# A change to a kernel

A Trainium2 kernel in raw Bass. Each change is traced through the code before it is run; then its result is given, and at the end why.

## The inputs

From the reference program:

~~~python
kernel_name = 'mk_dlrm_tower_d1_rec_r8_8ad175'
~~~

The reference program's inputs, by name, type and shape:

~~~text
dense_ctx: float32 [1024, 16]
ids: int32 [1024, 39]
tbl_0: float32 [12500, 16]
tbl_1: float32 [125000, 16]
tbl_2: float32 [125000, 16]
tbl_3: float32 [1250, 16]
tbl_4: float32 [1250, 16]
tbl_5: float32 [1250, 16]
tbl_6: float32 [1250, 16]
tbl_7: float32 [1250, 16]
tbl_8: float32 [12500, 16]
tbl_9: float32 [125000, 16]
tbl_10: float32 [12500, 16]
tbl_11: float32 [12500, 16]
tbl_12: float32 [1250, 16]
tbl_13: float32 [1000, 16]
tbl_14: float32 [1250, 16]
tbl_15: float32 [12500, 16]
tbl_16: float32 [12500, 16]
tbl_17: float32 [125000, 16]
tbl_18: float32 [125000, 16]
tbl_19: float32 [125000, 16]
tbl_20: float32 [1000, 16]
tbl_21: float32 [1000, 16]
tbl_22: float32 [125000, 16]
tbl_23: float32 [1250, 16]
tbl_24: float32 [125000, 16]
tbl_25: float32 [1000, 16]
tbl_26: float32 [12500, 16]
tbl_27: float32 [125000, 16]
tbl_28: float32 [125000, 16]
tbl_29: float32 [125000, 16]
tbl_30: float32 [125000, 16]
tbl_31: float32 [1250, 16]
tbl_32: float32 [1250, 16]
tbl_33: float32 [1250, 16]
tbl_34: float32 [1000, 16]
tbl_35: float32 [1250, 16]
tbl_36: float32 [1250, 16]
tbl_37: float32 [125000, 16]
tbl_38: float32 [125000, 16]
W_top1: float32 [400, 512]
b_top1: float32 [512]
W_top2: float32 [512, 256]
b_top2: float32 [256]
W_top3: float32 [256, 1]
L0_rec_f0: float32 [1521, 128]
L0_rec_f1: float32 [4992, 128]
L0_rec_f2: float32 [4992, 128]
~~~

## The kernel

This version passes the check below. Parts that the changes do not touch are left out, as marked.

~~~python
from contextlib import ExitStack
import concourse.bass as bass
from concourse import mybir
F32 = mybir.dt.float32
F32R = mybir.dt.float32r
I32 = mybir.dt.int32
ALU = mybir.AluOpType
ACT = mybir.ActivationFunctionType
AX = mybir.AxisListType
P = 128
B, NF, D = 1024, 39, 16
M = 128
BT = B // P
QG = 4
GB = P // QG
GN = GB * D
JT = GN // P
TB = P // D
TPB = QG * JT
NG = QG * BT
NT = TPB * BT
FC = NF + 1
SHIFTS = NF // 2 + 1
BLK = P // NF
K0 = -(-SHIFTS // BLK)
K0_ROWS = [NF * sum(k + K0 * j < SHIFTS for j in range(BLK)) for k in range(K0)]
SEL = BLK * NF
SEQ = SEL + K0 - 1
ROW_PARTS = [(0, NF), (NF, NF), (2 * NF, NF), (SEL, SEQ - SEL)]
RING = 3
CH = 10
CH_F = [range(4 * c, min(4 * c + 4, NF)) for c in range(CH)]
UNITS = CH // 2
UB = 3
SCALED_UNITS = (0, 2, 4)
SCALED = tuple(c for c in range(CH) if c // 2 in SCALED_UNITS)
NSC = len(SCALED)
SUM_SLOT = 3
R0, FUSE2, FUSE3, R1, JOIN, FUSE6, FUSE7, MERGE, R2 = 1, 2, 6, 10, 11, 12, 16, 20, 21
NST = 21
FREED = {0: R0, 1: R0, 2: FUSE2 + 3, 3: FUSE3 + 3, 4: R1, 5: R1, 6: FUSE6 + 3, 7: FUSE7 + 3, 8: R2, 9: R2}
SLOTS = JT * CH
AT_SUM = [12 + 3 * k for k in range(K0)]
AT_G = 5
AT_X = 2
AT_SCALARS = SLOTS - 1
L2_PARTS = 3
L2_F = NF // L2_PARTS
L2_SLICES = [range(0, 4), range(4, 7), range(7, 10), range(10, 13)]
EARLY = 16
FIRST_EARLY = 4
AHEAD = 10
# ... lines 53 to 55 left out
        bt, q = divmod(g, QG)
# ... lines 57 to 68 left out
        bt, q = divmod(g, QG)
# ... lines 70 to 78 left out
def mlp_in_group(g):
    bt, q = divmod(g, QG)
    if q == 0 and bt >= 2:
        return bt - 2
    return BT - 2 if g == NG - 1 else None
def mlp_tile(g):
    return 0 if g % QG == 0 else 1
S_USE = small_bank_uses()
C_USE = sum_bank_uses()
X_BEFORE = {u: sum(v[0] == "x" and S_USE[v] < n for v in S_USE) for u, n in S_USE.items()}
S_BEFORE = {u: n - X_BEFORE[u] for u, n in S_USE.items()}
def gathers_in_tile(t):
    if t < TPB - AHEAD:
        n, tiles = NF - EARLY, TPB - AHEAD
        return 1, range(EARLY + n * t // tiles, EARLY + n * (t + 1) // tiles)
    step, u = divmod(t + AHEAD, TPB)
    u, tiles = u - 2, TPB - 2
    if step + 1 >= BT or u < 0:
        return None
    return step + 1, range(NF * u // tiles, NF * (u + 1) // tiles)
def build(nc, dense, ids, tables, w1, b1, w2, b2, w3, f0, f1, f2, out):
    ctx = ExitStack()
    with ctx:
        def sb(name, shape, dt=F32):
            return ctx.enter_context(nc.sbuf_tensor(name, shape, dt))
        def ps(name, cols=512):
            return ctx.enter_context(nc.psum_tensor(name, [P, cols], F32))
        def sem(name):
            return ctx.enter_context(nc.semaphore(name))
        f1_high = sb("f1_high", [P, NF, M], F32R)
        f1_low = sb("f1_low", [P, NF, M], F32R)
        f2_sb = sb("f2_sb", [P, NF, M])
        f0_sum = sb("f0_sum", [SEL, K0, M])
        w1_sb = sb("w1_sb", [P, 3, 512])
        w1_dense = sb("w1_dense", [D, 512])
        w2_sb = sb("w2_sb", [P, 4, 256])
        w3_sb = sb("w3_sb", [P, 2])
        b1_sb = sb("b1_sb", [P, 4])
        b2_sb = sb("b2_sb", [P, 2])
# ... lines 118 to 120 left out
        rows = sb("rows", [P, NF * D])
        rows_seq = sb("rows_seq", [P, D, SEQ])
        x_seq = sb("x_seq", [SEQ, 2, P, D])
        base = sb("base", [SEL, 2, GN])
        shifted = sb("shifted", [SEL, K0 - 1, GN])
        pairs = sb("pairs", [SEL, RING, GN])
        cur0_high = sb("cur0_high", [P, 2, GN], F32R)
        cur0_low = sb("cur0_low", [P, 2, GN], F32R)
        x_col = sb("x_col", [P, QG, JT, FC])
        sum_a = sb("sum_a", [P, 2, M])
        sum_b = sb("sum_b", [P, 2, M])
        part = sb("part", [P, 2, M])
        cur1 = sb("cur1", [P, 2, M])
        x_block = sb("x_block", [P, 2, JT, TB * FC])
        G = sb("G", [P, 2 * FC * P])
        f1_raw = G[:, 0:NF * M]
        f0_mirror = G[0:SEL, FC * P:FC * P + K0 * M].rearrange("p (k m) -> p k m", m=M)
        dense_sb = G[:, FC * P + K0 * M:FC * P + K0 * M + BT * D].rearrange("p (t c) -> p t c", t=BT)
        z0, z2 = sb("z0", [P, 3 * P]), sb("z2", [P, P])
        z_dense = sb("z_dense", [D, B])
        h1 = sb("h1", [P, 4, P])
        h2 = sb("h2", [P, 2, P])
        y = sb("y", [1, B])
        Y = ps("Y", 2 * UB * 512)
        S = ps("S")
        C = ps("C")
        ids_in = sem("ids_in")
        gathered = sem("gathered")
        consts_made, block_ready, ones_set = sem("consts_made"), sem("block_ready"), sem("ones_set")
        mirror_zero, f0_in, f0_ready = sem("mirror_zero"), sem("f0_in"), sem("f0_ready")
        f1_in, f1_high_ready, f1_ready = [sem(f"f1_in{i}") for i in range(3)], sem("f1_high_ready"), sem("f1_ready")
        f2_in, dense_in, mlp_in = sem("f2_in"), sem("dense_in"), sem("mlp_in")
        dense_filled, dense_read = sem("dense_filled"), sem("dense_read")
        first_filled, first_read, rest_read = sem("first_filled"), sem("first_read"), sem("rest_read")
        first_rows, rows_taken, x_read = sem("first_rows"), sem("rows_taken"), sem("x_read")
        based = [sem("based_even"), sem("based_odd")]
        copied = [sem(f"copied{k}") for k in range(1, K0)]
        pool_copied = sem("pool_copied")
        first_pairs, pairs_ready = sem("first_pairs"), sem("pairs_ready")
        cur0_summed, cur0_high_ready, cur0_ready = sem("cur0_summed"), sem("cur0_high_ready"), sem("cur0_ready")
        c_read = sem("c_read")
        y_filled, scaled, acc_steps = sem("y_filled"), sem("scaled"), sem("acc_steps")
        s_filled, s_read, block_made = sem("s_filled"), sem("s_read"), sem("block_made")
        l2_filled = sem("l2_filled")
        m1_filled, m2_filled, m3_filled, y_ready = sem("m1_filled"), sem("m2_filled"), sem("m3_filled"), sem("y_ready")
        t1_filled, t1_read, t2_filled, t2_read, t3_filled = (
            sem("t1_filled"), sem("t1_read"), sem("t2_filled"), sem("t2_read"), sem("t3_filled"))
        y_out = sem("y_out")
        f1_cuts = [13, 26, 39]
        def f0_pieces():
            for k in range(K0):
                for p0 in range(0, K0_ROWS[k], NF):
                    a = [(f - K0 * (p0 // NF)) % NF for f in range(NF)]
                    b = [(f + k) % NF for f in range(NF)]
                    for mirror in (False, True)[:1 + (b != a)]:
                        src = [NF * v + u if mirror else NF * u + v for u, v in zip(a, b)]
                        cuts = [0] + [f for f in range(1, NF) if src[f] - src[f - 1] != NF + 1] + [NF]
                        for lo, hi in zip(cuts, cuts[1:]):
                            yield mirror, k, p0 + lo, hi - lo, src[lo], NF + 1
        pieces = list(f0_pieces())
        def load_f0(eng, mirrored):
            for mirror, k, p0, n, first, step in pieces:
                if mirror == mirrored:
                    dst = (f0_mirror if mirror else f0_sum)[p0:p0 + n, k, :]
                    eng.dma_start(dst, f0[first:first + step * (n - 1) + 1:step, :]).then_inc(f0_in, 16)
        def bank(t, c):
            b = 2 * ((UNITS * t + c // 2) % UB) + c % 2
            return Y[:, 512 * b:512 * (b + 1)]
        def unit(t, u):
            b = 2 * ((UNITS * t + u) % UB)
            return Y[:, 512 * b:512 * (b + 2)].rearrange("p (s m) -> p m s", m=M)
        def x_cols(bt, q):
            return x_seq[:, bt % 2, :, :].rearrange("p b d -> p (b d)")[:, GN * q:GN * (q + 1)]
        def g_half(bt):
            return G[:, (bt % 2) * (FC * P):(bt % 2 + 1) * (FC * P)].rearrange("p (f b) -> p f b", b=P)
        by_dim = rows[:].rearrange("p (f d) -> p d f", d=D)
        def row_part(lo, n):
            return rows_seq[:, :, lo:lo + n], by_dim[:, :, 0:n]
        def base_copy(eng, g, j):
            off = -K0 * j % NF
            eng.dma_start(base[j * NF:(j + 1) * NF, g % 2, :], x_cols(*divmod(g, QG))[off:off + NF, :])\
               .then_inc(based[g % 2], 16)
        POOL_COPIES = (5, 6)
        def shift_copy(eng, g, k):
            done = pool_copied if g == 0 and k in POOL_COPIES else copied[k - 1]
            cols = x_cols(*divmod(g, QG))
            r = K0_ROWS[k]
            eng.dma_start(shifted[0:r, k - 1, :], cols[k:k + r, :]).then_inc(done, 16)
        blk = ctx.enter_context(nc.Block())
        @blk.sync
        def _(sp):
            sp.dma_start(ids_sb[:], ids.rearrange("(t p) f -> p t f", p=P)).then_inc(ids_in, 16)
            load_f0(sp, False)
            sp.wait_ge(first_read, 4)
            for j in (0, 1):
                base_copy(sp, 0, j)
            for k in (2, 4):
                shift_copy(sp, 0, k)
            for g in range(1, NG):
                bt, q = divmod(g, QG)
                if bt == 0:
                    sp.wait_ge(rest_read, 4)
                elif q == 0:
                    sp.wait_ge(x_read, JT * bt)
                if g >= 3:
                    sp.wait_ge(pairs_ready, K0 * (g - 2))
                elif g == 2:
                    sp.wait_ge(first_pairs, K0)
                for j in range(BLK):
                    base_copy(sp, g, j)
                for k in range(1, K0):
                    if g >= 2:
                        sp.wait_ge(pairs_ready, K0 * (g - 2) + k + 1)
                    else:
                        sp.wait_ge(first_pairs, k + 1)
                    shift_copy(sp, g, k)
                if g == 1:
                    sp.dma_start(f2_sb[:], f2.rearrange("(f g) m -> g f m", g=M)).then_inc(f2_in, 16)
                    sp.dma_start(w1_sb[:], w1[0:3 * P, :].rearrange("(k p) n -> p k n", p=P)).then_inc(mlp_in, 16)
                    sp.dma_start(w1_dense[:], w1[3 * P:3 * P + D, :]).then_inc(mlp_in, 16)
                    sp.dma_start(w2_sb[:], w2.rearrange("(k p) n -> p k n", p=P)).then_inc(mlp_in, 16)
                    sp.dma_start(b1_sb[:], b1.rearrange("(m p) -> p m", p=P),
                                 allow_slow_non_contiguous=True).then_inc(mlp_in, 16)
                    sp.dma_start(b2_sb[:], b2.rearrange("(m p) -> p m", p=P),
                                 allow_slow_non_contiguous=True).then_inc(mlp_in, 16)
                    sp.dma_start(w3_sb[:], w3.rearrange("(k p) o -> p (k o)", p=P),
                                 allow_slow_non_contiguous=True).then_inc(mlp_in, 16)
            sp.wait_ge(c_read, C_USE["mlp", BT - 2, 2] + 1)
            sp.dma_start(out[0:B - P, :].rearrange("b o -> o b"), y[:, 0:B - P]).then_inc(y_out, 16)
            sp.wait_ge(y_ready, 1)
            sp.dma_start(out[B - P:B, :].rearrange("b o -> o b"), y[:, B - P:B]).then_inc(y_out, 16)
            sp.wait_ge(y_out, 32)
        @blk.gpsimd
        def _(pool):
            pool.memset(ident[:], 0.0).then_inc(consts_made, 1)
            pool.memset(block[:], 1.0).then_inc(consts_made, 1)
            pool.wait_ge(consts_made, 2)
            pool.affine_select(out=ident[:], in_=ident[:], compare_op=ALU.not_equal, fill=1.0, base=0,
                               pattern=[[-1, P]], channel_multiplier=1).then_inc(consts_made, 1)
            pool.affine_select(out=block[:], in_=block[:], compare_op=ALU.is_ge, fill=0.0, base=0,
                               pattern=[[-D, TB]], channel_multiplier=1).then_inc(block_ready, 1)
            pool.wait_ge(block_ready, 1)
            pool.affine_select(out=block[:], in_=block[:], compare_op=ALU.is_ge, fill=0.0, base=D - 1,
                               pattern=[[D, TB]], channel_multiplier=-1).then_inc(block_ready, 1)
            def gather(bt, fs):
                for f in fs:
                    pool.indirect_dma_start(
                        out=rows[:, f * D:(f + 1) * D], out_offset=None, in_=tables[f],
                        in_offset=bass.IndirectOffsetOnAxis(ap=ids_sb[:, bt, f:f + 1], axis=0),
                    ).then_inc(gathered, 16)
            def take_rows(bt, j):
                if j == 0:
                    pool.wait_ge(gathered, 16 * NF * (bt + 1))
                    if bt > 1:
                        pool.wait_ge(s_filled, S_USE["x", bt - 1, JT - 1] + 1)
                    else:
                        pool.wait_ge(first_filled, 4)
                lo, n = ROW_PARTS[j]
                pool.tensor_copy(*row_part(lo, n)).then_inc(rows_taken, 1)
            def spread(g):
                bt, q = divmod(g, QG)
                pool.wait_ge(s_read, S_BEFORE["scalars", g] + 1)
                if g >= 2:
                    pool.wait_ge(s_filled, S_USE["G", JT * (g - 1) - 1] + 1)
                for j in range(JT):
                    ins = pool.tensor_tensor(
                        x_block[:, q % 2, j, :].rearrange("p (b f) -> p b f", b=TB),
                        x_col[:, q, j, :].unsqueeze(1).broadcast_to([P, TB, FC]),
                        block[:].unsqueeze(2).broadcast_to([P, TB, FC]), ALU.mult)
                ins.then_inc(block_made, 1)
            def pair(g, k):
                z = K0 * g + k
                r = K0_ROWS[k]
                pool.wait_ge(cur0_summed, z - RING + 1)
                if k == 0:
                    pool.wait_ge(based[g % 2], 16 * BLK * (g // 2 + 1))
                    shift = x_cols(*divmod(g, QG))[0:r, :]
                else:
                    pool.wait_ge(copied[k - 1], 16 * (g if k in POOL_COPIES else g + 1))
                    shift = shifted[0:r, k - 1, :]
                pool.tensor_tensor(pairs[0:r, z % RING, :], shift, base[0:r, g % 2, :], ALU.mult)\
                    .then_inc(pairs_ready, 1)
            pool.wait_ge(ids_in, 16)
            gather(0, range(NF))
            pool.wait_ge(gathered, 16 * NF)
            pool.tensor_copy(*row_part(2 * NF, NF)).then_inc(first_rows, 1)
            pool.wait_ge(first_rows, 4)
            gather(1, range(FIRST_EARLY))
            pool.wait_ge(first_read, 4)
            for k in POOL_COPIES:
                shift_copy(pool, 0, k)
            gather(1, range(FIRST_EARLY, EARLY))
            pool.wait_ge(ones_set, 1)
            pool.wait_ge(block_ready, 2)
            spread(0)
            for g in range(NG):
                bt, q = divmod(g, QG)
                for j in range(JT):
                    t = JT * g + j
                    now = gathers_in_tile(t)
                    fs = list(now[1]) if now else []
                    if now and now[0] > 1 and now[1][0] == 0:
                        pool.wait_ge(rows_taken, len(ROW_PARTS) * (now[0] - 1))
                    if q == 1 and j >= 2 and bt + 1 < BT:
                        for part in ((0, 1), (2, 3))[j - 2]:
                            take_rows(bt + 1, part)
                    ks = ((0, 1, 2), (3, 4), (5, 6), ())[j] if g + 1 < NG else ()
                    for i in range(max(len(ks), len(fs))):
                        if i < len(ks):
                            pair(g + 1, ks[i])
                        if i < len(fs):
                            gather(now[0], fs[i:i + 1])
                    if j == JT - 1 and g + 1 < NG:
                        spread(g + 1)
        @blk.scalar
        def _(act):
            lo = 0
            for i, hi in enumerate(f1_cuts):
                act.dma_start(f1_raw[:, lo * M:hi * M].rearrange("p (f m) -> p f m", m=M),
                              f1.rearrange("(f g) m -> g f m", g=M)[:, lo:hi, :]).then_inc(f1_in[i], 16)
                lo = hi
            act.dma_start(dense_sb, dense.rearrange("(t p) c -> p t c", p=P)).then_inc(dense_in, 16)
            lo = 0
            for i, hi in enumerate(f1_cuts):
                act.wait_ge(f1_in[i], 16)
                act.activation(f1_high[:, lo:hi, :].rearrange("p f m -> p (f m)"), f1_raw[:, lo * M:hi * M],
                               ACT.Copy).then_inc(f1_high_ready, 1)
                lo = hi
            load_f0(act, True)
            for h in range(2):
                act.wait_ge(dense_filled, h + 1)
                act.activation(z_dense[:, h * 512:(h + 1) * 512], Y[0:D, (4 + h) * 512:(5 + h) * 512],
                               ACT.Copy).then_inc(dense_read, 1)
            act.wait_ge(gathered, 16 * NF)
            act.activation(*row_part(0, NF), ACT.Copy).then_inc(first_rows, 1)
            for i in (0, 2):
                act.wait_ge(first_filled, i + 1)
                act.activation(x_seq[:, 0, 0:GB, 4 * i:4 * i + 4],
                               Y[0:SEQ, 512 * i:512 * (i + 1)].rearrange("p (d b) -> p b d", d=4)[:, 0:GB, :],
                               ACT.Copy).then_inc(first_read, 1)
            act.wait_ge(first_read, 4)
            base_copy(act, 0, 2)
            for k in (1, 3):
                shift_copy(act, 0, k)
            for i in range(4):
                act.activation(x_seq[:, 0, GB:P, 4 * i:4 * i + 4],
                               Y[0:SEQ, 512 * i:512 * (i + 1)].rearrange("p (d b) -> p b d", d=4)[:, GB:P, :],
                               ACT.Copy).then_inc(rest_read, 1)
            def read_transposes(bt, i):
                act.wait_ge(s_filled, S_USE["x", bt, i] + 1)
                act.activation(x_seq[:, bt % 2, :, 4 * i:4 * i + 4],
                               S[0:SEQ, :].rearrange("p (d b) -> p b d", d=4), ACT.Copy).then_inc(x_read, 1)
            def read_scalars(g):
                act.wait_ge(s_filled, S_USE["scalars", g] + 1)
                act.activation(x_col[:, g % QG, :, 0:NF],
                               S[:, 0:JT * 2 * NF].rearrange("p (j f) -> p j f", j=JT)[:, :, 0:NF],
                               ACT.Copy).then_inc(s_read, 1)
            def split_cur0(g):
                act.wait_ge(cur0_summed, K0 * (g + 1))
                act.activation(cur0_high[:, g % 2, :], C[:], ACT.Copy).then_inc(cur0_high_ready, 1)
            def read_g(t):
                act.wait_ge(s_filled, S_USE["G", t] + 1)
                b0 = TB * (t % TPB)
                act.activation(g_half(t // TPB)[:, :, b0:b0 + TB],
                               S[:, 0:TB * FC].rearrange("p (b f) -> p f b", b=TB),
                               ACT.Copy).then_inc(s_read, 1)
            def scale_chunk(t, c):
                act.wait_ge(y_filled, CH * t + c + 1)
                where = bank(t, c)
                for i, f in enumerate(CH_F[c]):
                    ins = act.activation(where[:, i * M:(i + 1) * M], where[:, i * M:(i + 1) * M], ACT.Copy,
                                         scale=x_col[:, t // JT % QG, t % JT, f:f + 1])
                ins.then_inc(scaled, 1)
            def relu1(bt, n):
                act.wait_ge(m1_filled, n)
                for m in range(4):
                    ins = act.activation(h1[:, m, :], C[:, m * P:(m + 1) * P], ACT.Relu, bias=b1_sb[:, m:m + 1])
                ins.then_inc(c_read, 1)
            def relu2(bt, n):
                act.wait_ge(m2_filled, n)
                for m in range(2):
                    ins = act.activation(h2[:, m, :], C[:, m * P:(m + 1) * P], ACT.Relu, bias=b2_sb[:, m:m + 1])
                ins.then_inc(c_read, 1)
            def read_y(bt, n):
                act.wait_ge(m3_filled, n)
                act.activation(y[:, bt * P:(bt + 1) * P], C[0:1, 0:P], ACT.Copy).then_inc(c_read, 1)
            read_scalars(0)
            read_scalars(1)
            split_cur0(0)
            for g in range(NG):
                bt, q = divmod(g, QG)
                mlp = mlp_in_group(g)
                if mlp == 0:
                    act.wait_ge(mlp_in, 96)
                for j in range(JT):
                    t = JT * g + j
                    with_mlp = mlp is not None and j == mlp_tile(g)
                    for c in range(CH):
                        if c in SCALED:
                            scale_chunk(t, c)
                        if c == 1:
                            if q == 2 and bt + 1 < BT:
                                read_transposes(bt + 1, j)
                            if j == JT - 1 and g + 1 < NG:
                                split_cur0(g + 1)
                            if with_mlp:
                                relu1(mlp, mlp + 1)
                        if c == AT_G:
                            if t:
                                read_g(t - 1)
                            if with_mlp:
                                relu2(mlp, mlp + 1)
                    if with_mlp:
                        read_y(mlp, mlp + 1)
                    if j == JT - 1 and g + 2 < NG:
                        read_scalars(g + 2)
            read_g(NT - 1)
            for m in range(4):
                act.wait_ge(t1_filled, m + 1)
                act.activation(h1[:, m, :], Y[:, (2 + m) * 512:(2 + m) * 512 + P], ACT.Relu,
                               bias=b1_sb[:, m:m + 1]).then_inc(t1_read, 1)
            for m in range(2):
                act.wait_ge(t2_filled, m + 1)
                act.activation(h2[:, m, :], Y[:, m * 512:m * 512 + P], ACT.Relu,
                               bias=b2_sb[:, m:m + 1]).then_inc(t2_read, 1)
            act.wait_ge(t3_filled, 1)
            act.activation(y[:, B - P:B], S[0:1, 0:P], ACT.Copy).then_inc(y_ready, 1)
        @blk.vector
        def _(dve):
            dve.memset(f0_mirror[0:NF, 0, :], 0.0).then_inc(mirror_zero, 1)
            dve.memset(x_col[:, :, :, NF:FC], 1.0).then_inc(ones_set, 1)
            dve.wait_ge(f0_in, 16 * len(pieces))
            dve.wait_ge(mirror_zero, 1)
            n = K0 - 1
            dve.tensor_tensor(f0_sum[:, 0:n, :], f0_sum[:, 0:n, :], f0_mirror[:, 0:n, :], ALU.add).then_inc(f0_ready, 1)
            r = K0_ROWS[n]
            dve.tensor_tensor(f0_sum[0:r, n, :], f0_sum[0:r, n, :], f0_mirror[0:r, n, :], ALU.add).then_inc(f0_ready, 1)
            dve.wait_ge(gathered, 16 * NF)
            dve.tensor_copy(*row_part(NF, NF)).then_inc(first_rows, 1)
            dve.tensor_copy(*row_part(SEL, SEQ - SEL)).then_inc(first_rows, 1)
            for i in (1, 3):
                dve.wait_ge(first_filled, i + 1)
                dve.tensor_copy(x_seq[:, 0, 0:GB, 4 * i:4 * i + 4],
# ... lines 464 to 466 left out
            for i, hi in enumerate(f1_cuts):
                dve.wait_ge(f1_high_ready, i + 1)
                dve.tensor_tensor(f1_low[:, lo:hi, :].rearrange("p f m -> p (f m)"), f1_raw[:, lo * M:hi * M],
                                  f1_high[:, lo:hi, :].rearrange("p f m -> p (f m)").bitcast(F32),
                                  ALU.subtract).then_inc(f1_ready, 1)
                lo = hi
            for k in range(K0):
                r = K0_ROWS[k]
                if k >= RING:
                    dve.wait_ge(cur0_summed, k - RING + 1)
                if k == 0:
                    dve.wait_ge(first_read, 4)
                    dve.wait_ge(based[0], 16 * BLK)
                    shift = x_cols(0, 0)[0:r, :]
                else:
                    if k in POOL_COPIES:
                        dve.wait_ge(pool_copied, 16 * len(POOL_COPIES))
                    else:
                        dve.wait_ge(copied[k - 1], 16)
                    shift = shifted[0:r, k - 1, :]
                dve.tensor_tensor(pairs[0:r, k % RING, :], shift, base[0:r, 0, :], ALU.mult).then_inc(first_pairs, 1)
            def split_cur0(g):
                dve.wait_ge(cur0_high_ready, g + 1)
                dve.tensor_tensor(cur0_low[:, g % 2, :], C[:], cur0_high[:, g % 2, :].bitcast(F32),
                                  ALU.subtract).then_inc(cur0_ready, 1)
                dve.tensor_reduce(z0[:, GB * g % (3 * P):GB * g % (3 * P) + GB],
                                  C[:].rearrange("p (b d) -> p b d", d=D), AX.X, ALU.add).then_inc(c_read, 1)
            def layer2_read(bt, part):
                z = z2[:]
                dve.wait_ge(l2_filled, L2_PARTS * bt + part + 1)
                if part == 0:
                    dve.tensor_copy(z, C[:, 0:P]).then_inc(c_read, 1)
                else:
                    dve.wait_ge(c_read, C_USE["l2", bt, part])
                    dve.tensor_tensor(z, C[:, 0:P], z, ALU.add).then_inc(c_read, 1)
            def fuse(t, c, first, starts):
                n0 = NST * t
                q, j = t // JT % QG, t % JT
                dve.wait_ge(y_filled, CH * t + c + 1)
                for i, f in enumerate(CH_F[c]):
                    acc = (sum_a, sum_b)[(i + starts) % 2][:, t % 2, :]
                    src = bank(t, c)[:, i * M:(i + 1) * M]
                    x = x_col[:, q, j, f:f + 1]
                    if c == 2 and i == 1:
                        dve.tensor_scalar(acc, src, x, None, ALU.mult).then_inc(acc_steps, 1)
                    else:
                        before = first + i - 2
                        if c == 2 and i == 0:
                            before = R0
                        if c == 6:
                            before = (FUSE3 + 3, JOIN)[i] if i < 2 else before
                        dve.wait_ge(acc_steps, n0 + before)
                        dve.scalar_tensor_tensor(acc, src, x, acc, ALU.mult, ALU.add).then_inc(acc_steps, 1)
            def tile(t, g, q, j):
                n0 = NST * t
                dve.wait_ge(scaled, NSC * t + 2)
                dve.tensor_reduce(sum_a[:, t % 2, :], unit(t, 0), AX.X, ALU.add).then_inc(acc_steps, 1)
                fuse(t, 2, FUSE2, 0)
                fuse(t, 3, FUSE3, 0)
                if j == 0 and q and g >= QG:
                    layer2_read(g // QG - 1, q - 1)
                if j == JT - 1 and g + 1 < NG:
                    split_cur0(g + 1)
                dve.wait_ge(scaled, NSC * t + 4)
                dve.tensor_reduce(part[:, t % 2, :], unit(t, 2), AX.X, ALU.add).then_inc(acc_steps, 1)
                dve.wait_ge(acc_steps, n0 + R1)
                dve.tensor_tensor(sum_a[:, t % 2, :], sum_a[:, t % 2, :], part[:, t % 2, :], ALU.add)\
                   .then_inc(acc_steps, 1)
                fuse(t, 6, FUSE6, 1)
                fuse(t, 7, FUSE7, 1)
                dve.wait_ge(scaled, NSC * t + 6)
                dve.wait_ge(acc_steps, n0 + FUSE7 + 3)
                dve.tensor_tensor(bank(t, 9)[:, SUM_SLOT * M:], sum_a[:, t % 2, :], sum_b[:, t % 2, :], ALU.add)\
                   .then_inc(acc_steps, 1)
                dve.wait_ge(acc_steps, n0 + MERGE)
                dve.tensor_reduce(cur1[:, t % 2, :], unit(t, 4), AX.X, ALU.add).then_inc(acc_steps, 1)
            split_cur0(0)
            for g in range(NG):
                for j in range(JT):
                    tile(JT * g + j, g, g % QG, j)
            dve.wait_ge(l2_filled, L2_PARTS * (BT - 1) + 1)
            dve.tensor_copy(z2[:], C[:, 0:P]).then_inc(c_read, 1)
        @blk.tensor
        def _(pe):
# ... lines 551 to 557 left out
            def s_free(use):
                if S_BEFORE[use]:
                    pe.wait_ge(s_read, S_BEFORE[use])
                if X_BEFORE[use]:
                    pe.wait_ge(x_read, X_BEFORE[use])
            def transposes(bt, i):
                s_free(("x", bt, i))
                pe.wait_ge(rows_taken, len(ROW_PARTS) * bt)
                for n in range(4):
                    ins = pe.transpose(S[0:SEQ, n * P:(n + 1) * P], rows_seq[:, 4 * i + n, :], ident[:])
                ins.then_inc(s_filled, 1)
            def scalars(g):
                bt, q = divmod(g, QG)
                s_free(("scalars", g))
                if g == 0:
                    pe.wait_ge(first_read, 4)
                elif g < QG:
                    pe.wait_ge(rest_read, 4)
                else:
                    pe.wait_ge(x_read, JT * bt)
                for j in range(JT):
                    ins = pe.transpose(S[:, j * 2 * NF:(j + 1) * 2 * NF],
                                       x_cols(bt, q)[0:2 * NF, j * P:(j + 1) * P], ident[0:2 * NF, 0:2 * NF])
                ins.then_inc(s_filled, 1)
            def cur0_sum(g, k):
                z = K0 * g + k
                if k == 0 and g:
                    pe.wait_ge(c_read, C_USE["sum", g])
                if g:
                    pe.wait_ge(pairs_ready, z - K0 + 1)
                else:
                    pe.wait_ge(first_pairs, k + 1)
                r = K0_ROWS[k]
                pe.matmul(C[:], f0_sum[0:r, k, :], pairs[0:r, z % RING, :],
                          start=k == 0, stop=k == K0 - 1).then_inc(cur0_summed, 1)
            def g_product(t):
                s_free(("G", t))
                pe.wait_ge(acc_steps, NST * (t + 1))
                if t % JT == 0:
                    pe.wait_ge(block_made, t // JT + 1)
                pe.matmul(S[:, 0:TB * FC], cur1[:, t % 2, :], x_block[:, t // JT % 2, t % JT, :],
                          start=True, stop=True).then_inc(s_filled, 1)
            def layer2(bt, fs, first, end):
                half = g_half(bt)
                for f in fs:
                    ins = pe.matmul(C[:, 0:P], f2_sb[:, f, :], half[:, f, :], start=f == first, stop=f == end - 1)
                if fs[-1] == end - 1:
                    ins.then_inc(l2_filled, 1)
            def mlp1(bt, ms):
                cols = slice(P * bt, P * (bt + 1))
                for m in ms:
                    w = slice(m * P, (m + 1) * P)
                    pe.matmul(C[:, w], w1_dense[:, w], z_dense[:, cols], start=True, stop=False)
                    pe.matmul(C[:, w], w1_sb[:, 0, w], z0[:, P * (bt % 3):P * (bt % 3 + 1)], start=False, stop=False)
                    pe.matmul(C[:, w], w1_sb[:, 1, w], g_half(bt)[:, NF, :], start=False, stop=False)
                    ins = pe.matmul(C[:, w], w1_sb[:, 2, w], z2[:], start=False, stop=True)
                if ms[-1] == 3:
                    ins.then_inc(m1_filled, 1)
            def mlp2(bt):
                for m in range(2):
                    for k in range(4):
                        ins = pe.matmul(C[:, m * P:(m + 1) * P], w2_sb[:, k, m * P:(m + 1) * P], h1[:, k, :],
                                        start=k == 0, stop=k == 3)
                ins.then_inc(m2_filled, 1)
            def mlp3(bt):
                for k in range(2):
                    ins = pe.matmul(C[0:1, 0:P], w3_sb[:, k:k + 1], h2[:, k, :], start=k == 0, stop=k == 1)
                ins.then_inc(m3_filled, 1)
            def chunk(t, c):
                v = UNITS * t + c // 2 - UB
                if v >= 0 and (c % 2 == 0 or v % UNITS not in SCALED_UNITS):
                    pe.wait_ge(acc_steps, NST * (v // UNITS) + FREED[2 * (v % UNITS) + c % 2])
                g, j = divmod(t, JT)
                lo, hi = CH_F[c][0], CH_F[c][-1] + 1
# ... lines 632 to 637 left out
                pe.matmul(where, ch, wl, start=False, stop=False)
                pe.matmul(where, cl, wh, start=False, stop=True).then_inc(y_filled, 1)
            pe.wait_ge(first_rows, 4)
            for i in range(4):
                for n in range(4):
                    ins = pe.transpose(Y[0:SEQ, 512 * i + n * P:512 * i + (n + 1) * P], rows_seq[:, 4 * i + n, :], ident[:])
                ins.then_inc(first_filled, 1)
            scalars(0)
            pe.wait_ge(f0_ready, 2)
            for k in range(K0):
                cur0_sum(0, k)
            scalars(1)
            pe.wait_ge(f1_ready, len(f1_cuts))
            pe.wait_ge(dense_read, 2)
            pe.wait_ge(rest_read, 4)
            for g in range(NG):
                bt, q = divmod(g, QG)
                mlp = mlp_in_group(g)
                for s in range(SLOTS):
# ... lines 657 to 664 left out
                    if q and bt and s < len(L2_SLICES):
                        if s == 0:
                            pe.wait_ge(s_read, S_BEFORE["G", TPB * bt - 1] + 1)
                            pe.wait_ge(c_read, C_USE["l2", bt - 1, q - 1])
                        layer2(bt - 1, [L2_F * (q - 1) + f for f in L2_SLICES[s]], L2_F * (q - 1), L2_F * q)
                    if mlp is not None and j == mlp_tile(g):
# ... lines 671 to 691 left out
            def tail1(m, w, z, start, stop):
                return pe.matmul(Y[:, (2 + m) * 512:(2 + m) * 512 + P], w[:, m * P:(m + 1) * P], z,
                                 start=start, stop=stop)
# ... lines 695 to 722 left out
_INS = (["dense_ctx", "ids"] + [f"tbl_{i}" for i in range(39)]
        + ["W_top1", "b_top1", "W_top2", "b_top2", "W_top3", "L0_rec_f0", "L0_rec_f1", "L0_rec_f2"])
def kernel(**inputs):
# ... lines 726 to 731 left out
    for name in _INS:
        a = _np.ascontiguousarray(inputs[name])
        arrays[f"in_{name}_dram"] = a
        args[name] = nc.dram_tensor(f"in_{name}_dram", a.shape, _mybir.dt.from_np(a.dtype), kind="ExternalInput").ap()
    out = nc.dram_tensor("out_0_dram", (B, 1), _mybir.dt.float32, kind="ExternalOutput").ap()
# ... lines 737 to 742 left out
~~~

## The check

Each version is built for the chip and then run in the instruction-level simulator with its race detector on. The run must end, and the outputs must be finite and agree with the reference within bounds. A version can fail by a data race, a semaphore race, a deadlock, NaN or inf, wrong values, a read of memory that it has not written, or a refusal by the build. The simulator fills memory that was never written with NaN and refuses most reads of bytes that still belong to an earlier tile. The race detector takes semaphore waits and drains, with what follows from them, as order. Queue order serves between TensorE's matmuls and transposes, except in the row-tile case below; on another engine it does not order a compute instruction's write after an earlier compute instruction's read, whatever the distance. It also counts as data races, when nothing orders them, two engines on one PSUM bank and 32-partition quadrant, reads included; two matmuls from different row tiles of one tiling mode into one bank and quadrant; and two Pool instructions in which different Q7 cores both read or both write the same 16 partitions, the cores being counted from each operand's start partition. A wait on an engine's compute instruction covers its earlier compute instructions. Most reads of SBUF or PSUM bytes last written under another tensor's name are refused, padding included.

## Change 1, to the kernel above

~~~diff
--- before.py
+++ after.py
@@ -27,7 +27,7 @@
 SEL = BLK * NF
 SEQ = SEL + K0 - 1
 ROW_PARTS = [(0, NF), (NF, NF), (2 * NF, NF), (SEL, SEQ - SEL)]
-RING = 3
+RING = 2
 CH = 10
 CH_F = [range(4 * c, min(4 * c + 4, NF)) for c in range(CH)]
 UNITS = CH // 2
@@ -40,7 +40,8 @@
 NST = 21
 FREED = {0: R0, 1: R0, 2: FUSE2 + 3, 3: FUSE3 + 3, 4: R1, 5: R1, 6: FUSE6 + 3, 7: FUSE7 + 3, 8: R2, 9: R2}
 SLOTS = JT * CH
-AT_SUM = [12 + 3 * k for k in range(K0)]
+AT_SUM = [12, 15, 19, 23, 27, 31, 35]
+AT_ROUND = {(0, 1): 0, (0, 5): 1, (1, 1): 2, (1, 5): 3, (2, 1): 4, (2, 5): 5, (3, 1): 6}
 AT_G = 5
 AT_X = 2
 AT_SCALARS = SLOTS - 1
@@ -108,7 +109,8 @@
         f1_high = sb("f1_high", [P, NF, M], F32R)
         f1_low = sb("f1_low", [P, NF, M], F32R)
         f2_sb = sb("f2_sb", [P, NF, M])
-        f0_sum = sb("f0_sum", [SEL, K0, M])
+        f0_sum = sb("f0_sum", [SEL, K0, M], F32R)
+        f0_low = sb("f0_low", [SEL, K0, M], F32R)
         w1_sb = sb("w1_sb", [P, 3, 512])
         w1_dense = sb("w1_dense", [D, 512])
         w2_sb = sb("w2_sb", [P, 4, 256])
@@ -124,23 +126,26 @@
         base = sb("base", [SEL, 2, GN])
         shifted = sb("shifted", [SEL, K0 - 1, GN])
         pairs = sb("pairs", [SEL, RING, GN])
+        pairs_high = sb("pairs_high", [SEL, RING, GN], F32R)
+        pairs_low = sb("pairs_low", [SEL, RING, GN], F32R)
         cur0_high = sb("cur0_high", [P, 2, GN], F32R)
         cur0_low = sb("cur0_low", [P, 2, GN], F32R)
         x_col = sb("x_col", [P, QG, JT, FC])
         sum_a = sb("sum_a", [P, 2, M])
         sum_b = sb("sum_b", [P, 2, M])
-        part = sb("part", [P, 2, M])
+        part = sb("part", [P, M])
         cur1 = sb("cur1", [P, 2, M])
         x_block = sb("x_block", [P, 2, JT, TB * FC])
         G = sb("G", [P, 2 * FC * P])
         f1_raw = G[:, 0:NF * M]
         f0_mirror = G[0:SEL, FC * P:FC * P + K0 * M].rearrange("p (k m) -> p k m", m=M)
-        dense_sb = G[:, FC * P + K0 * M:FC * P + K0 * M + BT * D].rearrange("p (t c) -> p t c", t=BT)
+        f0_direct = G[0:SEL, FC * P + K0 * M:FC * P + 2 * K0 * M].rearrange("p (k m) -> p k m", m=M)
+        dense_sb = G[:, FC * P + 2 * K0 * M:FC * P + 2 * K0 * M + BT * D].rearrange("p (t c) -> p t c", t=BT)
         z0, z2 = sb("z0", [P, 3 * P]), sb("z2", [P, P])
         z_dense = sb("z_dense", [D, B])
         h1 = sb("h1", [P, 4, P])
         h2 = sb("h2", [P, 2, P])
-        y = sb("y", [1, B])
+        y = sb("y", [1, P])
         Y = ps("Y", 2 * UB * 512)
         S = ps("S")
         C = ps("C")
@@ -148,6 +153,7 @@
         gathered = sem("gathered")
         consts_made, block_ready, ones_set = sem("consts_made"), sem("block_ready"), sem("ones_set")
         mirror_zero, f0_in, f0_ready = sem("mirror_zero"), sem("f0_in"), sem("f0_ready")
+        f0_high_ready, f0_low_ready = sem("f0_high_ready"), sem("f0_low_ready")
         f1_in, f1_high_ready, f1_ready = [sem(f"f1_in{i}") for i in range(3)], sem("f1_high_ready"), sem("f1_ready")
         f2_in, dense_in, mlp_in = sem("f2_in"), sem("dense_in"), sem("mlp_in")
         dense_filled, dense_read = sem("dense_filled"), sem("dense_read")
@@ -157,6 +163,7 @@
         copied = [sem(f"copied{k}") for k in range(1, K0)]
         pool_copied = sem("pool_copied")
         first_pairs, pairs_ready = sem("first_pairs"), sem("pairs_ready")
+        pairs_rounded, first_low, low_ready = sem("pairs_rounded"), sem("first_low"), sem("low_ready")
         cur0_summed, cur0_high_ready, cur0_ready = sem("cur0_summed"), sem("cur0_high_ready"), sem("cur0_ready")
         c_read = sem("c_read")
         y_filled, scaled, acc_steps = sem("y_filled"), sem("scaled"), sem("acc_steps")
@@ -181,7 +188,7 @@
         def load_f0(eng, mirrored):
             for mirror, k, p0, n, first, step in pieces:
                 if mirror == mirrored:
-                    dst = (f0_mirror if mirror else f0_sum)[p0:p0 + n, k, :]
+                    dst = (f0_mirror if mirror else f0_direct)[p0:p0 + n, k, :]
                     eng.dma_start(dst, f0[first:first + step * (n - 1) + 1:step, :]).then_inc(f0_in, 16)
         def bank(t, c):
             b = 2 * ((UNITS * t + c // 2) % UB) + c % 2
@@ -245,11 +252,7 @@
                                  allow_slow_non_contiguous=True).then_inc(mlp_in, 16)
                     sp.dma_start(w3_sb[:], w3.rearrange("(k p) o -> p (k o)", p=P),
                                  allow_slow_non_contiguous=True).then_inc(mlp_in, 16)
-            sp.wait_ge(c_read, C_USE["mlp", BT - 2, 2] + 1)
-            sp.dma_start(out[0:B - P, :].rearrange("b o -> o b"), y[:, 0:B - P]).then_inc(y_out, 16)
-            sp.wait_ge(y_ready, 1)
-            sp.dma_start(out[B - P:B, :].rearrange("b o -> o b"), y[:, B - P:B]).then_inc(y_out, 16)
-            sp.wait_ge(y_out, 32)
+            sp.wait_ge(y_out, 16 * BT)
         @blk.gpsimd
         def _(pool):
             pool.memset(ident[:], 0.0).then_inc(consts_made, 1)
@@ -291,15 +294,28 @@
             def pair(g, k):
                 z = K0 * g + k
                 r = K0_ROWS[k]
-                pool.wait_ge(cur0_summed, z - RING + 1)
                 if k == 0:
                     pool.wait_ge(based[g % 2], 16 * BLK * (g // 2 + 1))
                     shift = x_cols(*divmod(g, QG))[0:r, :]
                 else:
                     pool.wait_ge(copied[k - 1], 16 * (g if k in POOL_COPIES else g + 1))
                     shift = shifted[0:r, k - 1, :]
+                if g == 1 and k < RING:
+                    pool.wait_ge(first_low, K0)
+                else:
+                    pool.wait_ge(low_ready, z - K0 - RING + 1)
                 pool.tensor_tensor(pairs[0:r, z % RING, :], shift, base[0:r, g % 2, :], ALU.mult)\
                     .then_inc(pairs_ready, 1)
+            def pair_low(g, k):
+                z = K0 * g + k
+                r = K0_ROWS[k]
+                pool.wait_ge(pairs_rounded, z + 1)
+                pool.tensor_tensor(pairs_low[0:r, z % RING, :], pairs[0:r, z % RING, :],
+                                   pairs_high[0:r, z % RING, :].bitcast(F32), ALU.subtract).then_inc(low_ready, 1)
+            LOW_STEPS = ((("pair", 0), ("pair", 1), ("low", 0), ("pair", 2), ("low", 1)),
+                         (("pair", 3), ("low", 2), ("pair", 4), ("low", 3)),
+                         (("pair", 5), ("low", 4), ("pair", 6), ("low", 5)),
+                         (("low", 6),))
             pool.wait_ge(ids_in, 16)
             gather(0, range(NF))
             pool.wait_ge(gathered, 16 * NF)
@@ -324,10 +340,11 @@
                     if q == 1 and j >= 2 and bt + 1 < BT:
                         for part in ((0, 1), (2, 3))[j - 2]:
                             take_rows(bt + 1, part)
-                    ks = ((0, 1, 2), (3, 4), (5, 6), ())[j] if g + 1 < NG else ()
-                    for i in range(max(len(ks), len(fs))):
-                        if i < len(ks):
-                            pair(g + 1, ks[i])
+                    steps = LOW_STEPS[j] if g + 1 < NG else ()
+                    for i in range(max(len(steps), len(fs))):
+                        if i < len(steps):
+                            kind, k = steps[i]
+                            (pair if kind == "pair" else pair_low)(g + 1, k)
                         if i < len(fs):
                             gather(now[0], fs[i:i + 1])
                     if j == JT - 1 and g + 1 < NG:
@@ -375,6 +392,17 @@
                 act.activation(x_col[:, g % QG, :, 0:NF],
                                S[:, 0:JT * 2 * NF].rearrange("p (j f) -> p j f", j=JT)[:, :, 0:NF],
                                ACT.Copy).then_inc(s_read, 1)
+            def round_pair(g, k):
+                z = K0 * g + k
+                r = K0_ROWS[k]
+                if g:
+                    act.wait_ge(pairs_ready, z - K0 + 1)
+                else:
+                    act.wait_ge(first_pairs, k + 1)
+                if z >= RING:
+                    act.wait_ge(cur0_summed, z - RING + 1)
+                act.activation(pairs_high[0:r, z % RING, :], pairs[0:r, z % RING, :], ACT.Copy)\
+                   .then_inc(pairs_rounded, 1)
             def split_cur0(g):
                 act.wait_ge(cur0_summed, K0 * (g + 1))
                 act.activation(cur0_high[:, g % 2, :], C[:], ACT.Copy).then_inc(cur0_high_ready, 1)
@@ -403,8 +431,18 @@
                 ins.then_inc(c_read, 1)
             def read_y(bt, n):
                 act.wait_ge(m3_filled, n)
-                act.activation(y[:, bt * P:(bt + 1) * P], C[0:1, 0:P], ACT.Copy).then_inc(c_read, 1)
+                if bt:
+                    act.wait_ge(y_out, 16 * bt)
+                act.activation(y[:], C[0:1, 0:P], ACT.Copy).then_inc(c_read, 1)
+                act.wait_ge(c_read, C_USE["mlp", bt, 2] + 1)
+                act.dma_start(out[bt * P:(bt + 1) * P, :].rearrange("b o -> o b"), y[:]).then_inc(y_out, 16)
             read_scalars(0)
+            act.wait_ge(f0_ready, 2)
+            act.activation(f0_sum[:, 0:K0 - 1, :], f0_direct[:, 0:K0 - 1, :], ACT.Copy).then_inc(f0_high_ready, 1)
+            r = K0_ROWS[K0 - 1]
+            act.activation(f0_sum[0:r, K0 - 1, :], f0_direct[0:r, K0 - 1, :], ACT.Copy).then_inc(f0_high_ready, 1)
+            for k in range(K0):
+                round_pair(0, k)
             read_scalars(1)
             split_cur0(0)
             for g in range(NG):
@@ -421,15 +459,17 @@
                         if c == 1:
                             if q == 2 and bt + 1 < BT:
                                 read_transposes(bt + 1, j)
-                            if j == JT - 1 and g + 1 < NG:
-                                split_cur0(g + 1)
                             if with_mlp:
                                 relu1(mlp, mlp + 1)
                         if c == AT_G:
+                            if j == JT - 1 and g + 1 < NG:
+                                split_cur0(g + 1)
                             if t:
                                 read_g(t - 1)
                             if with_mlp:
                                 relu2(mlp, mlp + 1)
+                        if (j, c) in AT_ROUND and g + 1 < NG:
+                            round_pair(g + 1, AT_ROUND[j, c])
                     if with_mlp:
                         read_y(mlp, mlp + 1)
                     if j == JT - 1 and g + 2 < NG:
@@ -444,17 +484,21 @@
                 act.activation(h2[:, m, :], Y[:, m * 512:m * 512 + P], ACT.Relu,
                                bias=b2_sb[:, m:m + 1]).then_inc(t2_read, 1)
             act.wait_ge(t3_filled, 1)
-            act.activation(y[:, B - P:B], S[0:1, 0:P], ACT.Copy).then_inc(y_ready, 1)
+            act.wait_ge(y_out, 16 * (BT - 1))
+            act.activation(y[:], S[0:1, 0:P], ACT.Copy).then_inc(y_ready, 1)
+            act.wait_ge(y_ready, 1)
+            act.dma_start(out[B - P:B, :].rearrange("b o -> o b"), y[:]).then_inc(y_out, 16)
         @blk.vector
         def _(dve):
             dve.memset(f0_mirror[0:NF, 0, :], 0.0).then_inc(mirror_zero, 1)
             dve.memset(x_col[:, :, :, NF:FC], 1.0).then_inc(ones_set, 1)
             dve.wait_ge(f0_in, 16 * len(pieces))
             dve.wait_ge(mirror_zero, 1)
-            n = K0 - 1
-            dve.tensor_tensor(f0_sum[:, 0:n, :], f0_sum[:, 0:n, :], f0_mirror[:, 0:n, :], ALU.add).then_inc(f0_ready, 1)
-            r = K0_ROWS[n]
-            dve.tensor_tensor(f0_sum[0:r, n, :], f0_sum[0:r, n, :], f0_mirror[0:r, n, :], ALU.add).then_inc(f0_ready, 1)
+            dve.tensor_tensor(f0_direct[:, 0:K0 - 1, :], f0_direct[:, 0:K0 - 1, :], f0_mirror[:, 0:K0 - 1, :], ALU.add)\
+               .then_inc(f0_ready, 1)
+            r = K0_ROWS[K0 - 1]
+            dve.tensor_tensor(f0_direct[0:r, K0 - 1, :], f0_direct[0:r, K0 - 1, :], f0_mirror[0:r, K0 - 1, :], ALU.add)\
+               .then_inc(f0_ready, 1)
             dve.wait_ge(gathered, 16 * NF)
             dve.tensor_copy(*row_part(NF, NF)).then_inc(first_rows, 1)
             dve.tensor_copy(*row_part(SEL, SEQ - SEL)).then_inc(first_rows, 1)
@@ -470,10 +514,19 @@
                                   f1_high[:, lo:hi, :].rearrange("p f m -> p (f m)").bitcast(F32),
                                   ALU.subtract).then_inc(f1_ready, 1)
                 lo = hi
+            dve.wait_ge(f0_high_ready, 2)
+            dve.tensor_tensor(f0_low[:, 0:K0 - 1, :], f0_direct[:, 0:K0 - 1, :],
+                              f0_sum[:, 0:K0 - 1, :].bitcast(F32), ALU.subtract).then_inc(f0_low_ready, 1)
+            r = K0_ROWS[K0 - 1]
+            dve.tensor_tensor(f0_low[0:r, K0 - 1, :], f0_direct[0:r, K0 - 1, :],
+                              f0_sum[0:r, K0 - 1, :].bitcast(F32), ALU.subtract).then_inc(f0_low_ready, 1)
+            def first_pair_low(k):
+                r = K0_ROWS[k]
+                dve.wait_ge(pairs_rounded, k + 1)
+                dve.tensor_tensor(pairs_low[0:r, k % RING, :], pairs[0:r, k % RING, :],
+                                  pairs_high[0:r, k % RING, :].bitcast(F32), ALU.subtract).then_inc(first_low, 1)
             for k in range(K0):
                 r = K0_ROWS[k]
-                if k >= RING:
-                    dve.wait_ge(cur0_summed, k - RING + 1)
                 if k == 0:
                     dve.wait_ge(first_read, 4)
                     dve.wait_ge(based[0], 16 * BLK)
@@ -484,7 +537,12 @@
                     else:
                         dve.wait_ge(copied[k - 1], 16)
                     shift = shifted[0:r, k - 1, :]
+                if k >= RING:
+                    dve.wait_ge(first_low, k - RING + 1)
                 dve.tensor_tensor(pairs[0:r, k % RING, :], shift, base[0:r, 0, :], ALU.mult).then_inc(first_pairs, 1)
+                if k:
+                    first_pair_low(k - 1)
+            first_pair_low(K0 - 1)
             def split_cur0(g):
                 dve.wait_ge(cur0_high_ready, g + 1)
                 dve.tensor_tensor(cur0_low[:, g % 2, :], C[:], cur0_high[:, g % 2, :].bitcast(F32),
@@ -525,14 +583,14 @@
                 fuse(t, 3, FUSE3, 0)
                 if j == 0 and q and g >= QG:
                     layer2_read(g // QG - 1, q - 1)
+                dve.wait_ge(scaled, NSC * t + 4)
+                dve.tensor_reduce(part[:], unit(t, 2), AX.X, ALU.add).then_inc(acc_steps, 1)
+                dve.wait_ge(acc_steps, n0 + R1)
+                dve.tensor_tensor(sum_a[:, t % 2, :], sum_a[:, t % 2, :], part[:], ALU.add)\
+                   .then_inc(acc_steps, 1)
+                fuse(t, 6, FUSE6, 1)
                 if j == JT - 1 and g + 1 < NG:
                     split_cur0(g + 1)
-                dve.wait_ge(scaled, NSC * t + 4)
-                dve.tensor_reduce(part[:, t % 2, :], unit(t, 2), AX.X, ALU.add).then_inc(acc_steps, 1)
-                dve.wait_ge(acc_steps, n0 + R1)
-                dve.tensor_tensor(sum_a[:, t % 2, :], sum_a[:, t % 2, :], part[:, t % 2, :], ALU.add)\
-                   .then_inc(acc_steps, 1)
-                fuse(t, 6, FUSE6, 1)
                 fuse(t, 7, FUSE7, 1)
                 dve.wait_ge(scaled, NSC * t + 6)
                 dve.wait_ge(acc_steps, n0 + FUSE7 + 3)
@@ -584,12 +642,14 @@
                 if k == 0 and g:
                     pe.wait_ge(c_read, C_USE["sum", g])
                 if g:
-                    pe.wait_ge(pairs_ready, z - K0 + 1)
+                    pe.wait_ge(low_ready, z - K0 + 1)
                 else:
-                    pe.wait_ge(first_pairs, k + 1)
+                    pe.wait_ge(first_low, k + 1)
                 r = K0_ROWS[k]
-                pe.matmul(C[:], f0_sum[0:r, k, :], pairs[0:r, z % RING, :],
-                          start=k == 0, stop=k == K0 - 1).then_inc(cur0_summed, 1)
+                high, low = pairs_high[0:r, z % RING, :], pairs_low[0:r, z % RING, :]
+                pe.matmul(C[:], f0_sum[0:r, k, :], high, start=k == 0, stop=False)
+                pe.matmul(C[:], f0_low[0:r, k, :], high, start=False, stop=False)
+                pe.matmul(C[:], f0_sum[0:r, k, :], low, start=False, stop=k == K0 - 1).then_inc(cur0_summed, 1)
             def g_product(t):
                 s_free(("G", t))
                 pe.wait_ge(acc_steps, NST * (t + 1))
@@ -643,7 +703,7 @@
                     ins = pe.transpose(Y[0:SEQ, 512 * i + n * P:512 * i + (n + 1) * P], rows_seq[:, 4 * i + n, :], ident[:])
                 ins.then_inc(first_filled, 1)
             scalars(0)
-            pe.wait_ge(f0_ready, 2)
+            pe.wait_ge(f0_low_ready, 2)
             for k in range(K0):
                 cur0_sum(0, k)
             scalars(1)
~~~

### Trace

1. Hunks in order.
- Constants: RING 3 to 2; AT_SUM becomes 12, 15, 19, 23, 27, 31, 35; AT_ROUND is new.
- Buffers: f0_sum turns F32R; f0_low, pairs_high, pairs_low are new; `part` and `y` shrink; f0_direct is a view of G and dense_sb moves behind it.
- Semaphores: f0_high_ready, f0_low_ready, pairs_rounded, first_low, low_ready.
- load_f0 targets f0_direct. Sync loses its output DMAs and waits y_out 16*BT.
- Pool: `pair` gets new waits; pair_low and LOW_STEPS are added.
- Scalar: round_pair, f0 rounding, read_y with its own DMA, split_cur0 moved to c == 5.
- Vector: f0_low, first_pair_low, single `part`, split_cur0 after fuse 6.
- Tensor: three F32R matmuls per sum in place of one.

2. Numbers: NF=39, SHIFTS=20, BLK=3, K0=7, SEL=117, SEQ=123, GN=512, NG=32, BT=8, TPB=16. K0_ROWS is 117 six times, then 78.

3. Does SBUF still fit? Bytes per partition: f1_high, f1_low, f2 59904; f0_sum, f0_low 7168; weights and biases 12320; rows, rows_seq 10368; x_seq 16384; base 4096; shifted 12288; three pairs buffers 12288; cur0 8192; x_col 2560; sums, part, cur1 3584; x_block 10240; G 40960; z0, z2, z_dense 6144; h1, h2 3072; y 512. That is 210080. The three left-out lines declare ids_sb, ident and block; taking [P,8,39], [P,128] and [P,8] from their use gives 1792. Total 211872 against about 208 KiB. It fits by about 1 KiB, with a little left for padding.

4. G views: f1_raw ends at column 4992, f0_mirror is 5120–6016, f0_direct 6016–6912, dense_sb 6912–7040 of 10240. They are disjoint. Columns past 5120 are next overwritten by read_g at t=16, behind an s_filled that PE raises after `pe.wait_ge(f0_low_ready, 2)`, so the last f0_direct read is done.

5. Are all f0 bytes written? Pieces cover each p0 block up to K0_ROWS[k]; the mirror is skipped only for k=0, p0=0, which the memset fills. The add waits f0_in and mirror_zero; Scalar waits f0_ready 2 and writes f0_sum; Vector waits f0_high_ready 2 and writes f0_low. Slot k=6 is touched only on 78 rows everywhere.

6. Startup ring, by hand. Vector makes pair 0 (slot 0) and pair 1 (slot 1), then low(0), waiting pairs_rounded 1. Pair 2 waits `first_low, k - RING + 1` = 1, so both readers of slot 0 are finished: the round is covered through low(0)'s wait. Round 2 waits cur0_summed 1; PE raised that on the third matmul after waiting first_low 1, so PE and low(0) have both finished with pairs_high slot 0. Low(2) waits pairs_rounded 3, which carries cur0_summed 1, so pairs_low slot 0 is free. The last trip, k=6, follows the same pattern.

7. Can startup deadlock? Scalar waits read_scalars(0) first; PE's scalars(0) precedes its f0_low_ready wait and needs only first_read, whose Vector half comes before the f0_high_ready wait. Scalar has issued its base and shift copies already. No cycle.

8. Steady ring counts. pair(1,0) is z=7, slot 1, last used by z=5; pair(1,1) is z=8, slot 0, last used by z=6. Both wait first_low 7. pair(1,2), z=9, waits low_ready 1, which is low(z=7). For z=14 the wait is 6, low(z=12). In general it names low(z-2), which had itself waited for round(z-2). Both slot readers are covered without relying on Pool queue order.

9. Steady round: pairs_ready z-6 is pair z; cur0_summed z-1 is sum z-2, and that sum waited low_ready for z-2, so Pool's read of pairs_high is covered. pair_low's wait z+1 makes its pairs_low slot free by the same chain. PE waits low_ready z-6. All Pool operands start at partition 0, so Q7 shares agree.

10. Does the interleaving deadlock? Lines 671–691, which place the sums, are left out; AT_SUM names the slots. Round 0 at (0,1) and round 1 at (0,5) need only last group's sums. Round 2 at (1,1) needs sum 0, slot 12: PE gets there needing low 0 and Y banks freed by the preceding tile, whose scaling Scalar has finished. Round 3 at (1,5) needs sum 1, slot 15, which needs low 1. Round 4 at (2,1) needs slot 19 and low 2; round 5 at (2,5) needs slot 23 and low 3; round 6 at (3,1) needs slot 27 and low 4. Every required round comes earlier in Scalar's order. Pool's list also puts low(k) before pair(k+2).

11. Other waits inside that path: for q=2, read_transposes at c=1 of tile 1 needs PE's transposes near slot 12; the sum there needs only round 0. In tile 3 slot 32 precedes sum 6. Spread comes after low 6 and needs an S read from the group before and the G product of tile 4g-1. No back edge.

12. split_cur0 at (3,5): sum 6 at slot 35 needs low 6, hence round 6 at (3,1), already issued. At c=1, the old place, it would precede slot 35; the move closes that. Vector's split now follows fuse 6, which needs PE slot 36 but no later Scalar scaling; the scaled 6 wait comes afterwards. split adds no acc_steps, so R1, JOIN and FUSE7 counts stand.

13. Single `part`: could tile t+1's reduce overwrite it under tile t's join? Queue order would not serve there, but fuse 6 at i=1 waits n0 + JOIN = 11, the join itself, before tile t+1.

14. Single `y`: read_y(bt) waits y_out 16*bt, so the preceding DMA has landed fully; the DMA waits c_read C_USE["mlp", bt, 2] + 1, the value Sync formerly used for bt=6. The tail waits 112, then y_ready; Sync waits 128. Only one output DMA is in flight at once, as the Trainium skill's DMA page asks of a shared semaphore.

15. C bank: sums run slots 12–35; layer2 uses slots 0–3 and MLP tile 0, or tile 1 only in g=31, where no sum runs. sum_bank_uses is left out, but the order of uses is unchanged. `start=k == 0` sits on the first matmul only, so later ones accumulate, as the skill's PSUM page describes.

16. Operand legality: both matmul operands are F32R, N=512 is one bank, start partitions are 0. Pool's new subtract reads and writes SBUF only. The Trainium skill does not say whether Pool rounds to F32R; an unrounded residual would alter only a small correction. The omitted low-by-low product is second order, as with f1 and cur0.

17. Weighing: no fault emerged. The riskiest access is round_pair overwriting a pairs_high slot still wanted by PE and by the low subtract, closed by `act.wait_ge(cur0_summed, z - RING + 1)`. Remaining doubts are the thin space margin and the unseen slot lines. The forecast is a pass.

Verdict before the run: it passes the check (chance of passing: 84 in 100).

### Result

The version passed the check. It also gave the right result on a Trainium2 chip.

## Why change 1 passed

A near version failed with a data race:

~~~text
RaceCondition: Single-core race (core 0)
WRITE(G) without proper synchronization with prior op WRITE(G) which is DVE instruction #2, but this WRITE is only synchronized with DVE instructions through #0. The current op is SDMA packets on HWDGE queue of SP (qSPDynamicHW) engines 0,1,2,3,4,5,6,7,8,9,10 (#46 on engine 0).
Prior Instruction I-7698 : DVE Memset out=[dt.float32@G_set+6784:[[10240, 117], [1, 128]]] mode=Const constant=0  update:S[mirror_zero]++1
[cut]
~~~

From that version to this one (the hunks that bear on the fault; 4 others are left out):

~~~diff
--- before.py
+++ after.py
@@ -430,12 +432,14 @@
             def read_y(bt, n):
                 act.wait_ge(m3_filled, n)
-                if bt >= 2:
-                    act.wait_ge(y_out, 16 * (bt - 1))
-                act.activation(y[:, bt % 2, :], C[0:1, 0:P], ACT.Copy).then_inc(c_read, 1)
+                if bt:
+                    act.wait_ge(y_out, 16 * bt)
+                act.activation(y[:], C[0:1, 0:P], ACT.Copy).then_inc(c_read, 1)
                 act.wait_ge(c_read, C_USE["mlp", bt, 2] + 1)
-                act.dma_start(out[bt * P:(bt + 1) * P, :].rearrange("b o -> o b"), y[:, bt % 2, :]).then_inc(y_out, 16)
+                act.dma_start(out[bt * P:(bt + 1) * P, :].rearrange("b o -> o b"), y[:]).then_inc(y_out, 16)
             read_scalars(0)
-            act.wait_ge(f0_ready, 1)
-            act.activation(f0_sum[:], f0_direct, ACT.Copy).then_inc(f0_high_ready, 1)
+            act.wait_ge(f0_ready, 2)
+            act.activation(f0_sum[:, 0:K0 - 1, :], f0_direct[:, 0:K0 - 1, :], ACT.Copy).then_inc(f0_high_ready, 1)
+            r = K0_ROWS[K0 - 1]
+            act.activation(f0_sum[0:r, K0 - 1, :], f0_direct[0:r, K0 - 1, :], ACT.Copy).then_inc(f0_high_ready, 1)
             for k in range(K0):
                 round_pair(0, k)
@@ -481,16 +485,16 @@
                                bias=b2_sb[:, m:m + 1]).then_inc(t2_read, 1)
             act.wait_ge(t3_filled, 1)
-            act.wait_ge(y_out, 16 * (BT - 2))
-            act.activation(y[:, (BT - 1) % 2, :], S[0:1, 0:P], ACT.Copy).then_inc(y_ready, 1)
+            act.wait_ge(y_out, 16 * (BT - 1))
+            act.activation(y[:], S[0:1, 0:P], ACT.Copy).then_inc(y_ready, 1)
             act.wait_ge(y_ready, 1)
-            act.dma_start(out[B - P:B, :].rearrange("b o -> o b"), y[:, (BT - 1) % 2, :]).then_inc(y_out, 16)
+            act.dma_start(out[B - P:B, :].rearrange("b o -> o b"), y[:]).then_inc(y_out, 16)
         @blk.vector
         def _(dve):
             dve.memset(f0_mirror[0:NF, 0, :], 0.0).then_inc(mirror_zero, 1)
-            dve.memset(f0_direct[:, K0 - 1, :], 0.0).then_inc(mirror_zero, 1)
             dve.memset(x_col[:, :, :, NF:FC], 1.0).then_inc(ones_set, 1)
             dve.wait_ge(f0_in, 16 * len(pieces))
-            dve.wait_ge(mirror_zero, 2)
-            dve.tensor_tensor(f0_direct[:, 0:K0 - 1, :], f0_direct[:, 0:K0 - 1, :], f0_mirror[:, 0:K0 - 1, :], ALU.add)
+            dve.wait_ge(mirror_zero, 1)
+            dve.tensor_tensor(f0_direct[:, 0:K0 - 1, :], f0_direct[:, 0:K0 - 1, :], f0_mirror[:, 0:K0 - 1, :], ALU.add)\
+               .then_inc(f0_ready, 1)
             r = K0_ROWS[K0 - 1]
             dve.tensor_tensor(f0_direct[0:r, K0 - 1, :], f0_direct[0:r, K0 - 1, :], f0_mirror[0:r, K0 - 1, :], ALU.add)\
@@ -511,6 +515,10 @@
                                   ALU.subtract).then_inc(f1_ready, 1)
                 lo = hi
-            dve.wait_ge(f0_high_ready, 1)
-            dve.tensor_tensor(f0_low[:], f0_direct, f0_sum[:].bitcast(F32), ALU.subtract).then_inc(f0_low_ready, 1)
+            dve.wait_ge(f0_high_ready, 2)
+            dve.tensor_tensor(f0_low[:, 0:K0 - 1, :], f0_direct[:, 0:K0 - 1, :],
+                              f0_sum[:, 0:K0 - 1, :].bitcast(F32), ALU.subtract).then_inc(f0_low_ready, 1)
+            r = K0_ROWS[K0 - 1]
+            dve.tensor_tensor(f0_low[0:r, K0 - 1, :], f0_direct[0:r, K0 - 1, :],
+                              f0_sum[0:r, K0 - 1, :].bitcast(F32), ALU.subtract).then_inc(f0_low_ready, 1)
             def first_pair_low(k):
                 r = K0_ROWS[k]
@@ -694,5 +704,5 @@
                 ins.then_inc(first_filled, 1)
             scalars(0)
-            pe.wait_ge(f0_low_ready, 1)
+            pe.wait_ge(f0_low_ready, 2)
             for k in range(K0):
                 cur0_sum(0, k)
~~~

The tightest place is slot k = 6 of `f0_direct`: SP's `load_f0` fills only 78 of its 117 rows, with no wait before those DMAs. This version never needs the other 39 rows. The add, Scalar's copy to `f0_sum` and Vector's `f0_low` subtract all use `[0:r, K0 - 1, :]`, and PE's matmuls use `[0:r, k, :]`, with r = 78 for this slot.

The near version instead cleared that slot with `dve.memset(f0_direct[:, K0 - 1, :], 0.0)`. Its message names the pair: the DVE memset at G+6784, 117 partitions by 128, and an SP HWDGE DMA writing G. The view starts at 5120 + 896 = 6016, and 6 × 128 more gives 6784. `mirror_zero` was waited on by Vector only, so nothing held SP's DMA behind the memset. The deciding rule, from the check and the message, is that a compute write and another engine's DMA write of the same bytes need a semaphore path.

The diff removes the memset and splits the whole-view copy and subtract into 117-row and 78-row instructions, with the waits on `f0_ready`, `f0_high_ready` and `f0_low_ready` now 2. The remaining `memset(f0_mirror[0:NF, 0, :])` meets no DMA: `(False, True)[:1 + (b != a)]` skips the mirror only for k = 0, p0 = 0, exactly those rows.

The trace in hindsight. The forecast was right. Step 5 decided it: "Slot k=6 is touched only on 78 rows everywhere" is why no clearing write has to be ordered against SP's loads, though the step does not spell out that ordering. Steps 3, 10, 11 and 15 lean partly on left-out lines: the three declarations, the placing of sums, transposes and G products, and the bank-use counts. The pass settles the space margin and the slot order for the build and simulator. Step 17 names the `pairs_high` ring as riskiest; its wait does hold, but the near version failed at the f0 start-up.

To carry over. When a staging buffer is partly filled by DMA, check whether any memset of it overlaps the DMA's rows without a semaphore between them; restricting every reader to the filled rows removes the need for that memset.
